# A change to a kernel

A Trainium2 kernel in raw Bass. Each change is traced through the code before it is run; then its result is given, and at the end why.

## The inputs

From the reference program:

~~~python
kernel_name = 'mk_cond_seq_d4_seqx_r8_7a886b'
~~~

The reference program's inputs, by name, type and shape:

~~~text
x: float32 [16, 128, 128]
itok_B_0_15: int32 [16]
itok_B_34_63: int32 [16]
fside_Bx16xSxS_0: float32 [16, 16, 128, 128]
itok_B_0_7: int32 [16]
itok_B_6_14: int32 [16]
mask_Bx1xSxS_bk0: bool [16, 1, 128, 128]
L0_cond_down_W: float32 [32, 128]
L0_cond_down_b: float32 [32]
L0_cond_up_W: float32 [128, 32]
L0_cond_up_b: float32 [128]
L0_cond_expert_W: float32 [16, 32, 32]
L0_cond_expert_b: float32 [16, 32]
L0_cond_domain_emb: float32 [16, 32]
L0_cond_ln_gamma: float32 [128]
L0_cond_ln_beta: float32 [128]
L1_cond_W_ada: float32 [128, 256]
L1_cond_b_ada: float32 [256]
L1_cond_Wq: float32 [128, 128]
L1_cond_bq: float32 [128]
L1_cond_Wk: float32 [128, 128]
L1_cond_bk: float32 [128]
L1_cond_Wv: float32 [128, 128]
L1_cond_bv: float32 [128]
L1_cond_Wo: float32 [128, 128]
L1_cond_bo: float32 [128]
L1_cond_W1: float32 [128, 512]
L1_cond_b1: float32 [512]
L1_cond_W2: float32 [512, 128]
L1_cond_b2: float32 [128]
L1_cond_g2: float32 [128]
L1_cond_beta2: float32 [128]
L2_cond_Wi: float32 [8, 128, 512]
L2_cond_bi: float32 [8, 512]
L2_cond_Wo: float32 [8, 512, 128]
L2_cond_bo: float32 [8, 128]
L2_cond_gamma: float32 [8, 128]
L2_cond_beta: float32 [8, 128]
L3_cond_ln_g: float32 [128]
L3_cond_ln_b: float32 [128]
L3_cond_subj_emb: float32 [32, 64]
L3_cond_hyp_w1: float32 [64, 128]
L3_cond_hyp_b1: float32 [128]
L3_cond_hyp_w2: float32 [128, 128]
L3_cond_hyp_b2: float32 [128]
L3_cond_sty_w1: float32 [128, 64]
L3_cond_sty_b1: float32 [64]
L3_cond_sty_w2: float32 [64, 256]
L3_cond_sty_b2: float32 [256]
L3_cond_router_w: float32 [128, 8]
L3_cond_exp_w1: float32 [8, 128, 512]
L3_cond_exp_b1: float32 [8, 512]
L3_cond_exp_w2: float32 [8, 512, 128]
L3_cond_exp_b2: float32 [8, 128]
~~~

## The kernel

This version passes the check below. Parts that the changes do not touch are left out, as marked.

~~~python
from contextlib import ExitStack
import numpy as np
import concourse.bass as bass
from concourse import mybir
F32, BF16 = mybir.dt.float32, mybir.dt.bfloat16
I32, U32, U8 = mybir.dt.int32, mybir.dt.uint32, mybir.dt.uint8
ALU = mybir.AluOpType
ACT = mybir.ActivationFunctionType
AX = mybir.AxisListType.X
B, S, D = 16, 128, 128
GB = 4
NG, GT = B // GB, GB * S
A0, E0 = 32, 16
H, DH = 16, 8
HQ = 4
NQ = H // HQ
# ... lines 17 to 23 stand in the diff
TWO_PI_PARTS = (6.28125, 0.0019340515136718750, 1.2556659146e-06)
ROUNDER = 12582912.0
SETUP_ID2 = 11
# ... lines 27 to 33 stand in the diff
    eng.wait_ge(sem, value)
def after_start(eng, sem, value):
    if not (isinstance(value, int) and value <= 0):
        eng.wait_ge(sem, value)
class Chain:
    def __init__(self, eng, sem, base=0):
        self.eng, self.sem, self.base, self.n = eng, sem, base, 0
    def did(self, ins):
        ins.then_inc(self.sem, 1)
        self.n += 1
    def join(self):
        self.eng.wait_ge(self.sem, self.base + self.n)
    def join_apart(self, met, met_value):
        wait_apart(self.eng, self.sem, self.base + self.n, met, met_value)
    def step(self, ins):
        self.did(ins)
        self.join()
# ... lines 51 to 54 left out
def build(nc, ctx, dram, out):
    def sb(name, shape, dt=F32):
        return ctx.enter_context(nc.sbuf_tensor(name, shape, dt))
    def sem(name):
        return ctx.enter_context(nc.semaphore(name))
    x_in = sb("x_in", [S, B, D])
    x2 = x_in
    l0_area = sb("l0_area", [128, 8192])
    xT = l0_area[:, 0:2048]
    hT = l0_area[0:A0, 2048:4096]
    eT = l0_area[0:A0 + 1, 4096:6144]
    x1 = l0_area[:, 6144:8192].rearrange("p (b d) -> p b d", b=B)
    w1e = l0_area[:, 0:4096].rearrange("p (e f) -> p e f", e=E3)
    w2e = l0_area[:, 4096:8192].rearrange("p (e c d) -> p e c d", e=E3, c=FC)
    xn1 = sb("xn1", [S, B, D])
# ... lines 70 to 73 left out
    biasx = sb("biasx", [S, GB, H, S])
    stack_area = sb("stack_area", [128, 2 * 2 * H * GT], BF16)
    qst = stack_area[:, 0:2 * H * GT].rearrange("p (r h t) -> p r h t", r=2, h=H)
    kst = stack_area[:, 2 * H * GT:].rearrange("p (r h t) -> p r h t", r=2, h=H)
# ... lines 78 to 83 left out
    combT = ff_area[0:E3, 12800:13312]
    xs_slot = ff_area[:, 13312:13824].rearrange("p (b d) -> p b d", b=GB)
# ... lines 86 to 100 stand in the diff
    wsel = sb("wsel", [A0, B, A0])
    yT = [sb(f"yT{p}", [D, GB, S]) for p in range(2)]
# ... lines 103 to 109 stand in the diff
    mres = sb("mres", [S, H])
# ... lines 111 to 113 left out
    ctxn = sb("ctxn", [S, D])
    ctx2T = sb("ctx2T", [D, S])
# ... lines 116 to 130 stand in the diff
    domb = sb("domb", [A0, B])
# ... lines 132 to 146 stand in the diff
    top = sb("top", [S, GB, 8])
    topi = sb("topi", [S, GB, 8], U32)
    topf = sb("topf", [S, GB, 8])
    gate = sb("gate", [S, 4, GB])
# ... lines 151 to 157 stand in the diff
        return ps[:, n, :].rearrange("p (a b) -> p a b", a=4)
# ... lines 159 to 171 stand in the diff
    setup_pe = sem("setup_pe")
    setup_a = sem("setup_a")
    xT_psum, xT_ready = sem("xT_psum"), sem("xT_ready")
    down_psum, gelu_ready = sem("down_psum"), sem("gelu_ready")
    exp_psum, eT_ready = sem("exp_psum"), sem("eT_ready")
    up_psum, up_read = sem("up_psum"), sem("up_read")
# ... lines 178 to 187 stand in the diff
    pv_done, ctxs_ready, ctxn_psum, ctxn_ready = (sem("pv_done"), sem("ctxs_ready"), sem("ctxn_psum"),
                                                  sem("ctxn_ready"))
    ctx2_psum, ctx2_ready, wo_psum, x2_ready = sem("ctx2_psum"), sem("ctx2_ready"), sem("wo_psum"), sem("x2_ready")
    l_act, den_v = sem("l_act"), sem("den_v")
# ... lines 192 to 202 left out
    e_logit, e_top, e_gate, e_comb, e_combT, e_cT, e_b2, e_acc = (
        sem(n) for n in ("e_logit", "e_top", "e_gate", "e_comb", "e_combT", "e_cT", "e_b2", "e_acc"))
# ... lines 205 to 242 stand in the diff
            for which, st_, pcs in ((0, qst, Q_PIECES), (1, kst, K_PIECES)):
                for c, p in enumerate(pcs):
                    sp.dma_start(st_[DH * c:DH * c + DH, par, :, :],
                                 scr[which, p, :, bass.ts(g, GT)].rearrange("(h r) t -> r h t", r=DH)
                                 ).then_inc(stack_in, 16)
        for g in range(NG):
            for which in range(2):
                store_pieces(g, which)
            if g == 0:
                sp.wait_ge(memsets, 2)
                sp.wait_ge(pieces_out[0], 16)
                sp.wait_ge(pieces_out[1], 16)
                load_stack(0, 0)
        sp.wait_ge(pieces_out[0], 16 * NG)
        sp.wait_ge(pieces_out[1], 16 * NG)
        def load_group(g):
            if not (isinstance(g, int) and g == 1):
                sp.wait_ge(scores_ready, (g - 1) * GB * NQ)
            sp.wait_ge(stack_in, g * 12 * 16)
            load_stack(g, g % 2)
            for j in range(GB):
                sp.wait_ge(xt_ready, ((g - 1) * GB + j + 1) * NQ)
# ... lines 265 to 282 left out
        def refill(g):
            for j in range(GB):
                wait_apart(sp, wo2_psum, (g - 1) * GB + j + 1, setup_v, SETUP_ID2)
                load_l2(g * GB + j, j)
            wait_apart(sp, x4_ready, g, setup_v, SETUP_ID2)
# ... lines 288 to 290 left out
        def store(g):
            sp.wait_ge(m_acc, (g + 1) * E3 * GB)
            sp.dma_start(out_rows[:, bass.ts(g, GB), :], x4[:, bass.ts(g, GB), :]).then_inc(stored, 16)
# ... lines 294 to 299 left out
        sp.wait_ge(stored, 16 * NG)
    @block.tensor
# ... lines 302 to 339 stand in the diff
            for j in range(GB):
# ... lines 341 to 355 stand in the diff
            for j in range(GB):
# ... lines 357 to 362 stand in the diff
                pe.wait_ge(yT_ready, g - 1)
# ... lines 364 to 368 left out
            for which, w in ((0, w_q), (1, w_k)):
                if g >= 1:
                    pe.wait_ge(qkf_ready, 2 * g - 1 + which)
                mm(ps[:, 2 + which, :], w[:, :], y).then_inc(qk_psum, 1)
            if g == 0:
                pe.wait_ge(up_read, NG)
            if g >= 2:
                pe.wait_ge(vy_read, g - 1)
            for j in range(GB):
                bank = 4 + 2 * (g % 2) + j // 2
# ... lines 379 to 398 stand in the diff
            for i in range(HQ):
                pe.matmul(bank4(2 + q % 2)[:, i, :], biasx[:, j, q * HQ + i, :], ident[:, :], start=(i == 0),
# ... lines 401 to 405 left out
        def values(t, j, q):
            pe.wait_ge(exp_ready, NQ * t + q + 1)
            if q == 0:
                pe.wait_ge(vaug_ready, t + 1)
# ... lines 410 to 430 left out
        def attend(t, g, j, first, last):
# ... lines 432 to 454 left out
            values(t, j, 1)
# ... lines 456 to 462 stand in the diff
        for q in range(NQ):
# ... lines 464 to 475 left out
        pe.wait_ge(exp_ready, NQ * B)
# ... lines 477 to 613 left out
    @block.scalar
# ... lines 615 to 643 stand in the diff
            act.wait_ge(yT_psum, g + 1)
            if g >= 2:
                act.wait_ge(vy_psum, g - 1)
            for j in range(GB):
                b = g * GB + j
                ins = affine(yT[g % 2][:, j, :], bank4(g % 2)[:, j, :], ada[:, 0, b:b + 1], ada[:, 1, b:b + 1])
            ins.then_inc(yT_ready, 1)
# ... lines 651 to 657 stand in the diff
            if not (isinstance(t, int) and t == 0):
                act.wait_ge(ctxn_psum, t)
            act.activation(ctxs[:, :, :], bank4(4), ACT.Copy).then_inc(ctxs_ready, 1)
        def context_turned(t):
# ... lines 662 to 664 left out
            act.activation(ctx2T[:, :], ps[:, 7, 0:128], ACT.Copy).then_inc(ctx2_ready, 1)
        def exponent(t, q):
            act.wait_ge(xt_ready, NQ * t + q + 1)
            if not (isinstance(t, int) and 4 * t + q < 2):
                act.wait_ge(pv_done, NQ * t + q - 1)
            act.activation(pT[q % 2], bank4(2 + q % 2), ACT.Exp).then_inc(exp_ready, 1)
        def attend(t, first):
# ... lines 672 to 674 left out
            if not first:
                act.wait_ge(xt_ready, NQ * t)
            act.activation(mT[:, :], ps[:, 5, 0:64].bitcast(BF16), ACT.Copy).then_inc(mT_ready, 1)
# ... lines 678 to 698 left out
        def ff_hidden(n, chunks):
            for c in chunks:
                act.wait_ge(w1_psum, FC * n + c + 1)
                act.activation(ff1T[:, c, :], ps[:, 4 + c % 2, :], ACT.Gelu_apprx_sigmoid,
                               bias=col(C_B1 + c)).then_inc(ff_ready, 1)
# ... lines 704 to 706 left out
        def l2_hidden(n, j):
# ... lines 708 to 710 left out
            for c in range(FC):
                ins = act.activation(h2T[j % 2][:, c, :], bank4(4 + j % 2)[:, c, :], ACT.Gelu,
                                     bias=bi2[:, c, bass.ds(n * GB + j, 1)])
# ... lines 714 to 723 left out
        def hidden(m, e):
            after_start(act, m_w2, m * E3 + e - 1)
            for c in range(FC):
                act.wait_ge(m_w1, FC * (m * E3 + e) + c + 1)
                act.activation(ffT[e % 2][:, c, :], ps[:, c % 2, :], ACT.Relu,
                               bias=b1e[:, e * FC + c:e * FC + c + 1]).then_inc(m_hid, 1)
# ... lines 730 to 761 left out
    def rsqrt(ch, v, var, eps, n):
# ... lines 763 to 766 left out
        for _ in range(3):
            ch.step(v.tensor_tensor(a, y, y, ALU.mult))
            ch.step(v.scalar_tensor_tensor(out=a, in0=a, scalar=-0.5, in1=ve, op0=ALU.mult, op1=ALU.mult))
            ch.step(v.scalar_tensor_tensor(out=y, in0=a, scalar=1.5, in1=y, op0=ALU.add, op1=ALU.mult))
# ... lines 771 to 777 stand in the diff
        rsqrt(ch, v, mv[:, 0:n, 1], eps, n)
    def apply_norm(v, o, i, j):
        return v.tensor_scalar(o, i, mv[:, j, 0:1], rs[:, 3, j:j + 1], ALU.subtract, ALU.mult)
# ... lines 781 to 787 stand in the diff
        ch.did(v.tensor_scalar(idf[:, 7, :], id0, -float(E0), None, ALU.add))
        ch.did(v.tensor_scalar(tmp[:, 0, :], tim, 40.0, FREQ, ALU.mult, ALU.mult))
# ... lines 790 to 812 left out
        v.wait_ge(setup_pe, 1)
        ch.did(v.tensor_copy(wsel[:, :, :], ps[0:A0, 4, :].rearrange("p (o b) -> p b o", o=A0)))
# ... lines 815 to 886 stand in the diff
                                                 -3.0e38, ALU.add, ALU.max, mx[:, j % 2, h:h + 1])
# ... lines 888 to 890 left out
            v.wait_ge(scores_read, NQ * (t + 1))
# ... lines 892 to 894 left out
            v.tensor_scalar(mp[:, 0:16], m, -1.0, None, ALU.mult).then_inc(att_v, 1)
            v.wait_ge(att_v, n + 1)
            v.scalar_tensor_tensor(out=mres[:, :], in0=m, scalar=-1.0, in1=mp[:, 0:16], op0=ALU.mult,
                                   op1=ALU.subtract).then_inc(att_v, 1)
# ... lines 899 to 901 left out
            v.tensor_tensor(mp[:, 32:48], mres[:, :], mp[:, 16:32], ALU.subtract).then_inc(mp_ready, 1)
# ... lines 903 to 929 left out
        for first, count in ((0, GB), (GB, B - GB)):
# ... lines 931 to 939 left out
        fc.step(v.scalar_tensor_tensor(out=sty[:, 0, :], in0=sty[:, 2, :], scalar=0.0, in1=sty[:, 3, :],
                                       op0=ALU.max, op1=ALU.add))
# ... lines 942 to 946 left out
        def norm4(sc, n):
# ... lines 948 to 958 left out
            v.tensor_tensor(x4[:, bass.ts(n, GB), :], r3, rows2[:, :, 2, :], ALU.add).then_inc(x4_ready, 1)
# ... lines 960 to 969 left out
        def token_norm(sc, n):
            v.wait_ge(e_hl, n + 1)
            norm_stats(sc, v, lambda j: hl[:, j, :], 1e-8)
            sl = bass.ts(n, GB)
# ... lines 974 to 976 left out
            for j in range(GB):
                ins = v.tensor_scalar(hfs[:, j, :], hl[:, j, :], rs[:, 3, j:j + 1], rs[:, 2, j:j + 1], ALU.mult, ALU.add)
                if j < GB - 1:
# ... lines 980 to 989 stand in the diff
            sc.did(v.tensor_copy(topf[:, :, :], topi[:, :, :]))
            v.tensor_tensor(gate[:, 0, :], top[:, :, 1], top[:, :, 0], ALU.subtract).then_inc(e_top, 1)
# ... lines 992 to 1001 left out
            v.tensor_tensor(combs[:, :, :], combs[:, :, :], comb2[:, :, :], ALU.add).then_inc(e_comb, 1)
            v.wait_ge(e_comb, n + 1)
            sc.step(v.tensor_copy(comb[:, bass.ts(n, GB), :], combs[:, :, :]))
        def add_bias(n):
            v.wait_ge(e_b2, n + 1)
            v.tensor_tensor(x4[:, bass.ts(n, GB), :], bank4(7), x4[:, bass.ts(n, GB), :], ALU.add).then_inc(e_acc, 1)
            v.wait_ge(e_acc, n + 1)
        def add_expert(m, e):
            v.wait_ge(m_w2, m * E3 + e + 1)
# ... lines 1011 to 1042 left out
        sc = Chain(v, side_v)
# ... lines 1044 to 1052 left out
    @block.gpsimd
    def _(pool):
# ... lines 1055 to 1109 stand in the diff
            pool.wait_ge(xs_ready, 1 if isinstance(n, int) and n == 0 else 2)
            pool.tensor_tensor(x2[:, bass.ts(n, GB), :], x2[:, bass.ts(n, GB), :],
                               rows[:, 4:5, :].to_broadcast([S, GB, D]), ALU.add).then_inc(x2b_ready, 1)
            pool.wait_ge(x2b_ready, n + 1)
        def keep_columns(n):
            pool.wait_ge(e_hfs, n + 1)
            pool.tensor_copy(hcols[:, bass.ts(n, GT)].rearrange("p (b s) -> p b s", b=GB), hfs).then_inc(e_hcols, 1)
# ... lines 1117 to 1121 left out
        with pool.Fori(2, NG) as n:
            pool.wait_ge(xs_psum, n)
            pool.tensor_copy(xs_slot, xs1[:, bass.ts(n, GB), :]).then_inc(xs_staged, 1)
# ... lines 1125 to 1131 stand in the diff
    from concourse.bass_utils import run_bass_kernel_spmd
    def arr(name):
        return np.asarray(inputs[name])
    def column(v):
        n = v.shape[0]
        if n > 128:
            return v.reshape(-1, 128).T
# ... lines 1139 to 1144 stand in the diff
    cc = np.zeros((128, 32), np.float32)
    cc[:, 0] = np.arange(128)
    cc[:, 1] = np.concatenate([freq, freq])
    cc[half:, 2] = np.float32(np.pi / 2)
# ... lines 1149 to 1184 stand in the diff
        a = np.ascontiguousarray(a)
# ... lines 1186 to 1190 left out
~~~

## The check

Each version is built for the chip and then run in the instruction-level simulator with its race detector on. The run must end, and the outputs must be finite and agree with the reference within bounds. A version can fail by a data race, a semaphore race, a deadlock, NaN or inf, wrong values, a read of memory that it has not written, or a refusal by the build. The simulator fills memory that was never written with NaN and refuses most reads of bytes that still belong to an earlier tile. The race detector takes semaphore waits and drains, with what follows from them, as order. Queue order serves between TensorE's matmuls and transposes, except in the row-tile case below; on another engine it does not order a compute instruction's write after an earlier compute instruction's read, whatever the distance. It also counts as data races, when nothing orders them, two engines on one PSUM bank and 32-partition quadrant, reads included; two matmuls from different row tiles of one tiling mode into one bank and quadrant; and two Pool instructions in which different Q7 cores both read or both write the same 16 partitions, the cores being counted from each operand's start partition. A wait on an engine's compute instruction covers its earlier compute instructions. Most reads of SBUF or PSUM bytes last written under another tensor's name are refused, padding included.

## Change 1, to the kernel above

~~~diff
--- before.py
+++ after.py
@@ -17,7 +17,9 @@
 FF, FC = 512, 4
 E2, E3 = 8, 8
 SUB, SE = 32, 64
+N_CONST, N_EARLY, N_WEIGHT = 200, 1632, 1832
 CW = 32
+C_VECTORS = 14
 MASKED = -1.0e30
 Q_PIECES = (0, 0, 1, 1, 0, 2)
 K_PIECES = (0, 1, 0, 1, 2, 0)
@@ -27,7 +29,7 @@
 SETUP_ONEHOT = 14
 SETUP_ANGLE = 22
 SETUP_WSEL = 24
-SETUP_ADA = 29
+SETUP_ADA = 28
 def wait_apart(eng, sem, value, met, met_value):
     value = value if isinstance(value, int) else eng.to_reg(value)
     eng.wait_ge(met, met_value)
@@ -86,15 +88,9 @@
     w2slot = [biasx[:, j, 0:8, :].rearrange("p a b -> p (a b)") for j in range(GB)]
     rows2 = biasx[:, :, 8:11, :]
     early = y_rows[:, :, :].rearrange("p b d -> p (b d)")
-    bi_sb = early[0:E2, 0:512]
-    w_h1 = early[0:SE, 512:640]
-    w_h2 = early[:, 640:768]
-    w_s1 = early[:, 768:832]
-    w_s2 = early[0:64, 832:1088]
-    sel_small = early[0:SUB, 1088:1216]
-    w_down = early[:, 1216:1248]
-    w_up = early[0:A0 + 1, 1248:1376]
-    w_ada = early[:, 1376:1632]
+    w_down, w_up, sel_small = early[:, 0:32], early[0:A0 + 1, 32:160], early[0:SUB, 160:288]
+    bi_sb, w_h1, w_h2 = early[0:E2, 288:800], early[0:SE, 800:928], early[:, 928:1056]
+    w_s1, w_s2, w_ada = early[:, 1056:1120], early[0:64, 1120:1376], early[:, 1376:1632]
     p_area = sb("p_area", [128, 1024])
     pT = [p_area[:, 512 * p:512 * p + 512].rearrange("p (h q) -> p h q", h=HQ) for p in range(2)]
     ew0 = p_area[0:E0 + 1, :]
@@ -103,7 +99,7 @@
     qkf = [sb(f"qkf{p}", [D, GT]) for p in range(2)]
     pieces = [sb(f"pieces{p}", [D, 3, GT], BF16) for p in range(2)]
     vaug = [sb(f"vaug{p}", [S, H, CW]) for p in range(2)]
-    mneg = [sb(f"mneg{p}", [S, S], BF16) for p in range(2)]
+    mneg = sb("mneg", [S, S])
     mask = sb("mask", [S, B, S], U8)
     msel = sb("msel", [128, H], BF16)
     mx = sb("mx", [S, 2, H])
@@ -116,15 +112,14 @@
     den = sb("den", [S, H])
     rden = sb("rden", [S, H])
     nanfix = sb("nanfix", [S, B])
-    ident = sb("ident", [128, 128])
+    packed = sb("packed", [128, N_CONST])
+    ident, cst, iota8 = packed[:, 0:128], packed[:, 128:160], packed[:, 160:168]
+    cols = packed[:, 168:200]
     identb = sb("identb", [128, 128], BF16)
-    maskedb = sb("maskedb", [128, 128], BF16)
-    cst = sb("cst", [128, 32])
     ids = sb("ids", [128, 4, B], I32)
     idf = sb("idf", [128, 8, B])
     oh = sb("oh", [128, 5, B])
     id2 = sb("id2", [1, B], I32)
-    cols = sb("cols", [128, 64])
     rows = sb("rows", [128, 5, D])
     tmp = sb("tmp", [128, 8, B])
     ada = sb("ada", [D, 2, B])
@@ -132,15 +127,10 @@
     bi2 = sb("bi2", [128, FC, B])
     sty = sb("sty", [D, 4, B])
     hyp = sb("hyp", [128, 4, B])
-    w_q = sb("w_q", [D, D])
-    w_k = sb("w_k", [D, D])
-    w_vi = sb("w_vi", [D, 2 * D])
-    w_o = sb("w_o", [D, D])
-    w_1 = sb("w_1", [D, FF])
-    w_2 = sb("w_2", [128, FC, D])
-    w_r = sb("w_r", [D, E3])
-    be2 = sb("be2", [E3, D])
-    b1e = sb("b1e", [128, E3 * FC])
+    weights = sb("weights", [128, N_WEIGHT])
+    w_q, w_k, w_vi, w_o = weights[:, 0:128], weights[:, 128:256], weights[:, 256:512], weights[:, 512:640]
+    w_1, w_2 = weights[:, 640:1152], weights[:, 1152:1664].rearrange("p (c d) -> p c d", c=FC)
+    w_r, be2, b1e = weights[:, 1664:1672], weights[0:E3, 1672:1800], weights[:, 1800:1832]
     st = sb("st", [128, B, 6])
     mv = sb("mv", [128, B, 2])
     rs = sb("rs", [128, 4, B])
@@ -151,7 +141,6 @@
     comb = sb("comb", [S, B, E3])
     comb2 = sb("comb2", [S, GB, E3])
     combs = sb("combs", [S, GB, E3])
-    iota8 = sb("iota8", [128, 8])
     ps = ctx.enter_context(nc.psum_tensor("ps", [128, 8, 512], F32))
     scr = nc.dram_tensor("qk_pieces", [2, 3, 128, B * S], BF16).ap()
     def bank4(n):
@@ -159,13 +148,13 @@
     IOTA, FREQ, PHASE, TURN = (cst[:, i:i + 1] for i in range(4))
     hsel = cst[:, 8:24]
     (C_DOWN, C_ADA0, C_ADA1, C_BQ, C_BK, C_G2, C_BETA2, C_LNG, C_LNB, C_HB1, C_HB2, C_SB1, C_SG, C_SB,
-     C_B1) = range(15)
+     C_B1) = range(C_VECTORS + 1)
     def flat(x):
         return x.rearrange("p b d -> p (b d)")
     def col(i, n=128):
         return cols[0:n, i:i + 1]
     x_loaded = [sem(f"x_loaded{g}") for g in range(NG)]
-    small_loaded = sem("small_loaded")
+    first_loaded, early_loaded, weights_loaded = sem("first_loaded"), sem("early_loaded"), sem("weights_loaded")
     bias_loaded = [sem(f"bias_loaded{j}") for j in range(GB)]
     memsets = sem("memsets")
     setup_v = sem("setup_v")
@@ -178,10 +167,10 @@
     xa_ready, x1_ready, pool_own = sem("xa_ready"), sem("x1_ready"), sem("pool_own")
     xn1_ready, yT_psum, yT_ready = sem("xn1_ready"), sem("yT_psum"), sem("yT_ready")
     qk_psum, qkf_ready, vy_psum, vy_read = sem("qk_psum"), sem("qkf_ready"), sem("vy_psum"), sem("vy_read")
-    piece1, rest1, piece2, piece3 = sem("piece1"), sem("rest1"), sem("piece2"), sem("piece3")
+    pieces_v, pieces_p, piece3 = sem("pieces_v"), sem("pieces_p"), [sem("piece3_q"), sem("piece3_k")]
     pieces_out = [sem(f"pieces_out{p}") for p in range(2)]
     stack_in = sem("stack_in")
-    vaug_ready, mneg_ready = sem("vaug_ready"), sem("mneg_ready")
+    vaug_ready, mneg_ready, bias_masked = sem("vaug_ready"), sem("mneg_ready"), sem("bias_masked")
     scores_ready, scores_read = sem("scores_ready"), sem("scores_read")
     mp_ready, mT_psum, mT_ready = sem("mp_ready"), sem("mT_psum"), sem("mT_ready")
     xt_ready, exp_ready = sem("xt_ready"), sem("exp_ready")
@@ -205,38 +194,29 @@
     m_w1, m_hid, m_w2, m_acc = (sem(n) for n in ("m_w1", "m_hid", "m_w2", "m_acc"))
     stored = sem("stored")
     block = ctx.enter_context(nc.Block())
-    small = [
-        (ident[:, :], dram["c_ident"]), (cst[:, :], dram["c_cols"]), (iota8[:, :], dram["c_iota8"].partition_broadcast(128)),
-        (ids[:, 0, :], dram["itok_B_0_15"].partition_broadcast(128)),
-        (ids[:, 1, :], dram["itok_B_34_63"].partition_broadcast(128)),
-        (ids[:, 2, :], dram["itok_B_0_7"].partition_broadcast(128)),
-        (ids[:, 3, :], dram["itok_B_6_14"].partition_broadcast(128)),
-        (ew0[0:E0, :], dram["expert_W"]), (ew0[E0:E0 + 1, :], dram["c_eye_row"]),
-        (sel_small[0:E0, 64:96], dram["expert_b"]), (sel_small[0:E0, 96:128], dram["domain_emb"]),
-        (w_down[:, :], dram["down_WT"]), (w_up[:, :], dram["up_WTb"]),
-        (cols[:, 0:C_B1 + FC], dram["cols"]), (w_ada[:, :], dram["W_ada"]),
-        (rows[:, :, :], dram["rows"].partition_broadcast(128)),
-        (w_q[:, :], dram["Wq"]), (w_k[:, :], dram["Wk"]), (w_vi[:, 0:D], dram["Wv"]), (w_vi[:, D:2 * D], dram["c_ident"]),
-        (w_o[:, :], dram["Wo"]), (w_1[:, :], dram["W1"]), (w_2[:, :, :], dram["W2"]),
-        (sel_small[0:SUB, 0:64], dram["subj_emb"]), (bi_sb[:, :], dram["bi"]),
-        (w_h1[:, :], dram["hyp_w1"]), (w_h2[:, :], dram["hyp_w2"]), (w_s1[:, :], dram["sty_w1"]),
-        (w_s2[:, :], dram["sty_w2"]), (w_r[:, :], dram["router_w"]), (be2[:, :], dram["exp_b2"]),
-        (b1e[:, :], dram["exp_b1T"]), (mask[:, :, :], dram["mask"]),
-    ]
-    N_SMALL = 16 * len(small)
+    FIRST, EARLY, WEIGHTS = 16 * 4, 16, 16 * 3
     @block.sync
     def _(sp):
         x_dram = dram["x"].rearrange("b s d -> s b d")
         def load_bias(b, j):
             sp.dma_start(biasx[:, j, :, :], dram["attn_bias"][b]).then_inc(bias_loaded[j], 16)
-        for g in range(NG):
+        def load_x(g):
             sp.dma_start(x_in[:, g * GB:(g + 1) * GB, :], x_dram[:, g * GB:(g + 1) * GB, :]).then_inc(x_loaded[g], 16)
-        for dst, src in small:
-            sp.dma_start(dst, src).then_inc(small_loaded, 16)
+        sp.dma_start(ids[:, :, :], dram["ids"].partition_broadcast(128)).then_inc(first_loaded, 16)
+        sp.dma_start(packed[:, :], dram["consts"]).then_inc(first_loaded, 16)
+        load_x(0)
+        sp.dma_start(early[:, 0:288], dram["early"][:, 0:288]).then_inc(first_loaded, 16)
+        sp.dma_start(ew0, dram["adapters"]).then_inc(first_loaded, 16)
+        for g in range(1, NG):
+            load_x(g)
+        sp.dma_start(early[:, 288:N_EARLY], dram["early"][:, 288:N_EARLY]).then_inc(early_loaded, 16)
+        sp.dma_start(rows[:, :, :], dram["rows"].partition_broadcast(128)).then_inc(weights_loaded, 16)
+        sp.dma_start(weights[:, :], dram["weights"]).then_inc(weights_loaded, 16)
+        sp.dma_start(mask[:, :, :], dram["mask"]).then_inc(weights_loaded, 16)
         for j in range(GB):
             load_bias(j, j)
         def store_pieces(g, which):
-            sp.wait_ge(piece3, 2 * g + which + 1)
+            sp.wait_ge(piece3[which], g + 1)
             sp.dma_start(scr[which, :, :, g * GT:(g + 1) * GT].rearrange("p d t -> d p t"),
                          pieces[which][:, :, :]).then_inc(pieces_out[which], 16)
         def load_stack(g, par):
@@ -302,38 +282,30 @@
     def _(pe):
         def mm(o, l, r, start=True, stop=True, **kw):
             return pe.matmul(o, l, r, start=start, stop=stop, **kw)
-        pe.wait_ge(small_loaded, N_SMALL)
+        def turn_x(g):
+            pe.wait_ge(x_loaded[g], 16)
+            if g >= 2:
+                pe.wait_ge(xT_ready, g - 1)
+            for j in range(GB):
+                ins = pe.transpose(bank4(g % 2)[:, j, :], x_in[:, g * GB + j, :], ident[:, :])
+            ins.then_inc(xT_psum, 1)
+        pe.wait_ge(first_loaded, FIRST)
+        turn_x(0)
+        turn_x(1)
         pe.wait_ge(setup_v, SETUP_ONEHOT)
         for o in range(A0):
             ins = mm(ps[0:A0, 4, o * B:(o + 1) * B], ew0[:, o * A0:(o + 1) * A0], oh[0:E0 + 1, 0, :])
         ins.then_inc(setup_pe, 1)
         mm(ps[0:A0, 5, 0:B], sel_small[0:E0, 64:96], oh[0:E0, 0, :], stop=False)
         mm(ps[0:A0, 5, 0:B], sel_small[0:E0, 96:128], oh[0:E0, 1, :], start=False).then_inc(setup_pe, 1)
-        for c in range(FC):
-            ins = mm(ps[:, 6, 32 + c * B:32 + (c + 1) * B], bi_sb[:, c * 128:(c + 1) * 128], oh[0:E2, 2, :])
-        mm(ps[0:SE, 7, 0:B], sel_small[0:SUB, 0:64], oh[0:SUB, 3, :]).then_inc(setup_pe, 1)
-        pe.wait_ge(setup_a, 1)
-        for i in range(2):
-            ins = mm(ps[:, 6, i * B:(i + 1) * B], w_ada[:, i * D:(i + 1) * D], tmp[:, 7, :])
-        ins.then_inc(setup_pe, 1)
-        for g in range(NG):
-            pe.wait_ge(x_loaded[g], 16)
-            if g >= 2:
-                pe.wait_ge(xT_ready, g - 1)
-            for j in range(GB):
-                ins = pe.transpose(bank4(g % 2)[:, j, :], x_in[:, g * GB + j, :], ident[:, :])
-            ins.then_inc(xT_psum, 1)
-        pe.wait_ge(setup_a, 2)
-        mm(ps[:, 7, 16:32], w_h1[:, :], hyp[0:SE, 0, :]).then_inc(setup_pe, 1)
+        turn_x(2)
+        turn_x(3)
         for g in range(NG):
             pe.wait_ge(xT_ready, g + 1)
             if g >= 2:
                 pe.wait_ge(gelu_ready, g - 1)
             mm(ps[0:A0, 2 + g % 2, :], w_down[:, :], xT[:, g * GT:(g + 1) * GT]).then_inc(down_psum, 1)
-        pe.wait_ge(setup_a, 3)
-        mm(ps[:, 7, 32:48], w_h2[:, :], hyp[:, 1, :]).then_inc(setup_pe, 1)
-        pe.wait_ge(setup_v, SETUP_WSEL)
-        for g in range(NG):
+        def adapt(g):
             pe.wait_ge(gelu_ready, g + 1)
             if g >= 2:
                 pe.wait_ge(eT_ready, g - 1)
@@ -341,15 +313,7 @@
                 b = g * GB + j
                 ins = mm(ps[0:A0, 4 + g % 2, j * S:(j + 1) * S], wsel[:, b, :], hT[:, b * S:(b + 1) * S])
             ins.then_inc(exp_psum, 1)
-        pe.wait_ge(setup_a, 4)
-        mm(ps[0:64, 7, 48:64], w_s1[:, :], hyp[:, 2, :]).then_inc(setup_pe, 1)
-        pe.wait_ge(setup_a, 5)
-        mm(ps[:, 7, 64:80], w_s2[:, 0:128], hyp[0:64, 3, :])
-        mm(ps[:, 7, 80:96], w_s2[:, 128:256], hyp[0:64, 3, :]).then_inc(setup_pe, 1)
-        pe.wait_ge(setup_a, 6)
-        pe.wait_ge(memsets, 1)
-        pe.wait_ge(setup_v, SETUP_ADA)
-        for g in range(NG):
+        def up(g):
             pe.wait_ge(eT_ready, g + 1)
             if g >= 2:
                 pe.wait_ge(up_read, g - 1)
@@ -357,6 +321,36 @@
                 b = g * GB + j
                 ins = mm(bank4(6 + g % 2)[:, j, :], eT[:, b * S:(b + 1) * S], w_up[:, :])
             ins.then_inc(up_psum, 1)
+        pe.wait_ge(memsets, 1)
+        pe.wait_ge(setup_v, SETUP_WSEL)
+        adapt(0)
+        adapt(1)
+        up(0)
+        adapt(2)
+        up(1)
+        pe.wait_ge(early_loaded, EARLY)
+        for c in range(FC):
+            mm(ps[:, 0, 32 + c * B:32 + (c + 1) * B], bi_sb[:, c * 128:(c + 1) * 128], oh[0:E2, 2, :])
+        mm(ps[0:SE, 1, 96:112], sel_small[0:SUB, 0:64], oh[0:SUB, 3, :]).then_inc(setup_pe, 1)
+        pe.wait_ge(setup_a, 1)
+        for i in range(2):
+            ins = mm(ps[:, 0, i * B:(i + 1) * B], w_ada[:, i * D:(i + 1) * D], tmp[:, 7, :])
+        ins.then_inc(setup_pe, 1)
+        adapt(3)
+        pe.wait_ge(setup_a, 2)
+        mm(ps[:, 1, 112:128], w_h1[:, :], hyp[0:SE, 0, :]).then_inc(setup_pe, 1)
+        up(2)
+        pe.wait_ge(setup_a, 3)
+        mm(ps[:, 1, 128:144], w_h2[:, :], hyp[:, 1, :]).then_inc(setup_pe, 1)
+        up(3)
+        pe.wait_ge(setup_a, 4)
+        mm(ps[0:64, 1, 144:160], w_s1[:, :], hyp[:, 2, :]).then_inc(setup_pe, 1)
+        pe.wait_ge(setup_a, 5)
+        mm(ps[:, 1, 160:176], w_s2[:, 0:128], hyp[0:64, 3, :])
+        mm(ps[:, 1, 176:192], w_s2[:, 128:256], hyp[0:64, 3, :]).then_inc(setup_pe, 1)
+        pe.wait_ge(setup_a, 6)
+        pe.wait_ge(setup_v, SETUP_ADA)
+        pe.wait_ge(weights_loaded, WEIGHTS)
         for g in range(NG):
             pe.wait_ge(xn1_ready, g + 1)
             if g >= 2:
@@ -379,20 +373,16 @@
                 ins = mm(ps[:, bank, (j % 2) * 256:(j % 2) * 256 + 256], yT[g % 2][:, j, :], w_vi[:, :])
             ins.then_inc(vy_psum, 1)
         def scores(tn, gn, jn, q):
-            if q == 0:
-                pe.wait_ge(mneg_ready, tn + 1)
-                if jn == 0:
-                    pe.wait_ge(stack_in, (gn + 1) * 12 * 16)
+            if q == 0 and jn == 0:
+                pe.wait_ge(stack_in, (gn + 1) * 12 * 16)
             if not (isinstance(tn, int) and 4 * tn + q < 2):
                 pe.wait_ge(scores_read, NQ * tn + q - 1)
             par = gn % 2
             for i in range(HQ):
                 h = q * HQ + i
-                mm(bank4(q % 2)[:, i, :], qst[:, par, h, jn * S:(jn + 1) * S],
-                         kst[:, par, h, jn * S:(jn + 1) * S], start=(i == 0), stop=False,
-                         skip_group_check=True)
-            mm(bank4(q % 2), maskedb[:, :], mneg[jn % 2][:, :].unsqueeze(1).to_broadcast([128, HQ, S]),
-               start=False, skip_group_check=True).then_inc(scores_ready, 1)
+                ins = mm(bank4(q % 2)[:, i, :], qst[:, par, h, jn * S:(jn + 1) * S],
+                         kst[:, par, h, jn * S:(jn + 1) * S])
+            ins.then_inc(scores_ready, 1)
         def turn(t, j, q):
             if not (isinstance(t, int) and 4 * t + q < 2):
                 pe.wait_ge(exp_ready, NQ * t + q - 1)
@@ -456,7 +446,7 @@
             turn(t, j, 3)
             values(t, j, 2)
             values(t, j, 3)
-        pe.wait_ge(memsets, 5)
+        pe.wait_ge(memsets, 4)
         pe.wait_ge(yT_ready, NG)
         pe.wait_ge(qkf_ready, 2 * NG)
         pe.wait_ge(vy_read, NG)
@@ -615,29 +605,29 @@
     def _(act):
         def affine(o, i, scale, bias):
             return act.activation(o, i, ACT.Identity, scale=scale, bias=bias)
+        act.preload_act_table(ACT.Gelu)
+        for g in range(NG):
+            act.wait_ge(xT_psum, g + 1)
+            act.activation(xT[:, g * GT:(g + 1) * GT], ps[:, g % 2, :], ACT.Copy).then_inc(xT_ready, 1)
+        for g in range(NG):
+            act.wait_ge(down_psum, g + 1)
+            act.activation(hT[:, g * GT:(g + 1) * GT], ps[0:A0, 2 + g % 2, :], ACT.Gelu,
+                           bias=col(C_DOWN, A0)).then_inc(gelu_ready, 1)
         act.wait_ge(setup_v, SETUP_ANGLE)
         act.activation(tmp[:, 6, :], tmp[:, 5, :], ACT.Sin).then_inc(l_act, 1)
         act.wait_ge(l_act, 1)
         act.activation(tmp[:, 7, :], tmp[:, 6, :], ACT.Silu).then_inc(setup_a, 1)
-        act.preload_act_table(ACT.Gelu)
         act.wait_ge(setup_pe, 3)
-        act.activation(hyp[0:SE, 0, :], ps[0:SE, 7, 0:B], ACT.Copy).then_inc(setup_a, 1)
-        for g in range(NG):
-            act.wait_ge(xT_psum, g + 1)
-            act.activation(xT[:, g * GT:(g + 1) * GT], ps[:, g % 2, :], ACT.Copy).then_inc(xT_ready, 1)
+        act.activation(hyp[0:SE, 0, :], ps[0:SE, 1, 96:112], ACT.Copy).then_inc(setup_a, 1)
         act.wait_ge(setup_pe, 5)
-        act.activation(hyp[:, 1, :], ps[:, 7, 16:32], ACT.Relu, bias=col(C_HB1)).then_inc(setup_a, 1)
-        for g in range(NG):
-            act.wait_ge(down_psum, g + 1)
-            act.activation(hT[:, g * GT:(g + 1) * GT], ps[0:A0, 2 + g % 2, :], ACT.Gelu,
-                           bias=col(C_DOWN, A0)).then_inc(gelu_ready, 1)
+        act.activation(hyp[:, 1, :], ps[:, 1, 112:128], ACT.Relu, bias=col(C_HB1)).then_inc(setup_a, 1)
         act.wait_ge(setup_pe, 6)
-        affine(hyp[:, 2, :], ps[:, 7, 32:48], 1.0, col(C_HB2)).then_inc(setup_a, 1)
+        affine(hyp[:, 2, :], ps[:, 1, 128:144], 1.0, col(C_HB2)).then_inc(setup_a, 1)
         act.wait_ge(setup_pe, 7)
-        act.activation(hyp[0:64, 3, :], ps[0:64, 7, 48:64], ACT.Relu, bias=col(C_SB1, 64)).then_inc(setup_a, 1)
+        act.activation(hyp[0:64, 3, :], ps[0:64, 1, 144:160], ACT.Relu, bias=col(C_SB1, 64)).then_inc(setup_a, 1)
         act.wait_ge(setup_pe, 8)
-        affine(sty[:, 2, :], ps[:, 7, 64:80], 1.0, col(C_SG)).then_inc(l_act, 1)
-        affine(sty[:, 1, :], ps[:, 7, 80:96], 1.0, col(C_SB)).then_inc(setup_a, 1)
+        affine(sty[:, 2, :], ps[:, 1, 160:176], 1.0, col(C_SG)).then_inc(l_act, 1)
+        affine(sty[:, 1, :], ps[:, 1, 176:192], 1.0, col(C_SB)).then_inc(setup_a, 1)
         act.wait_ge(setup_v, SETUP_ADA)
         act.preload_act_table(ACT.Exp)
         for g in range(NG):
@@ -651,7 +641,9 @@
             for which, cb, sc in ((0, C_BQ, DH ** -0.5), (1, C_BK, 1.0)):
                 act.wait_ge(qk_psum, 2 * g + which + 1)
                 if g >= 1:
-                    act.wait_ge(piece3, 2 * g - 1 + which)
+                    act.wait_ge(piece3[which], g)
+                    act.wait_ge(pieces_out[which], 16 * g)
+                affine(pieces[which][:, 0, :], ps[:, 2 + which, :], sc, col(cb))
                 affine(qkf[which][:, :], ps[:, 2 + which, :], sc, col(cb)).then_inc(qkf_ready, 1)
         def context_out(t):
             act.wait_ge(pv_done, NQ * (t + 1))
@@ -771,7 +763,7 @@
     def norm_stats(ch, v, src, eps, n=GB):
         for j in range(n):
             ch.did(v.bn_stats(st[:, j, :], src(j)))
-        ch.join_apart(small_loaded, N_SMALL)
+        ch.join_apart(first_loaded, FIRST)
         for j in range(n):
             ch.did(v.bn_aggr(mv[:, j, :], st[:, j, :]))
         ch.join()
@@ -781,7 +773,7 @@
     @block.vector
     def _(v):
         ch = Chain(v, setup_v)
-        v.wait_ge(small_loaded, N_SMALL)
+        v.wait_ge(first_loaded, FIRST)
         ch.step(v.tensor_copy(idf[:, 0:4, :], ids[:, :, :]))
         id0, tim, i2, i3 = (idf[:, i, :] for i in range(4))
         ch.did(v.tensor_scalar(idf[:, 4, :], id0, 0.0, float(E0 - 1), ALU.max, ALU.min))
@@ -815,72 +807,81 @@
         v.wait_ge(setup_pe, 2)
         ch.did(v.tensor_copy(domb[:, :], ps[0:A0, 5, 0:B]))
         assert ch.n == SETUP_WSEL, ch.n
-        v.wait_ge(setup_pe, 4)
-        ch.did(v.tensor_copy(bi2[:, :, :], ps[:, 6, 32:32 + FC * B].rearrange("p (c b) -> p c b", c=FC)))
-        ch.did(v.tensor_scalar(ada[:, 0, :], ps[:, 6, 0:B], col(C_ADA0), 1.0, ALU.add, ALU.add))
-        ch.did(v.tensor_scalar(ada[:, 1, :], ps[:, 6, B:2 * B], col(C_ADA1), None, ALU.add))
-        ch.did(v.tensor_reduce(nanfix[:, :], mask[:, :, :], AX, ALU.min))
-        ch.did(v.tensor_scalar(col(C_BQ), col(C_BQ), DH ** -0.5, None, ALU.mult))
-        ch.join()
-        assert ch.n == SETUP_ADA, ch.n
-        ch.step(v.tensor_scalar(nanfix[:, :], nanfix[:, :], 3.0e38, 3.0e38, ALU.mult, ALU.mult))
-        ch.step(v.tensor_scalar(nanfix[:, :], nanfix[:, :], 0.0, None, ALU.mult))
+        def adaptive():
+            v.wait_ge(setup_pe, 4)
+            ch.did(v.tensor_copy(bi2[:, :, :], ps[:, 0, 32:32 + FC * B].rearrange("p (c b) -> p c b", c=FC)))
+            ch.did(v.tensor_scalar(ada[:, 0, :], ps[:, 0, 0:B], col(C_ADA0), 1.0, ALU.add, ALU.add))
+            ch.did(v.tensor_scalar(ada[:, 1, :], ps[:, 0, B:2 * B], col(C_ADA1), None, ALU.add))
+            ch.did(v.tensor_scalar(col(C_BQ), col(C_BQ), DH ** -0.5, None, ALU.mult))
+            assert ch.n == SETUP_ADA, ch.n
+        def all_masked():
+            v.wait_ge(weights_loaded, WEIGHTS)
+            ch.step(v.tensor_reduce(nanfix[:, :], mask[:, :, :], AX, ALU.min))
+            ch.step(v.tensor_scalar(nanfix[:, :], nanfix[:, :], 3.0e38, 3.0e38, ALU.mult, ALU.mult))
+            ch.step(v.tensor_scalar(nanfix[:, :], nanfix[:, :], 0.0, None, ALU.mult))
         lc = Chain(v, l0_v)
-        for g in range(NG):
+        def domain_bias(g):
             v.wait_ge(exp_psum, g + 1)
             v.tensor_tensor(eT[0:A0, g * GT:(g + 1) * GT].rearrange("p (b s) -> p b s", b=GB),
                             ps[0:A0, 4 + g % 2, :].rearrange("p (b s) -> p b s", b=GB),
                             domb[:, g * GB:(g + 1) * GB].unsqueeze(2).to_broadcast([A0, GB, S]),
                             ALU.add).then_inc(eT_ready, 1)
-        def l0_first(g):
+        def norms(g):
+            first = list(range(g * GB, (g + 1) * GB)) if g < NG else []
+            second = list(range((g - 1) * GB, g * GB)) if g else []
+            if first:
+                v.wait_ge(up_psum, g + 1)
+                v.tensor_tensor(x1[:, first[0]:first[0] + GB, :], bank4(6 + g % 2), x_in[:, first[0]:first[0] + GB, :],
+                                ALU.add).then_inc(up_read, 1)
+                v.wait_ge(up_read, g + 1)
+            if second:
+                v.wait_ge(x1_ready, g)
+            both = first + second
+            norm_stats(lc, v, lambda j: x1[:, both[j], :], 1e-5, len(both))
+            for j, b in enumerate(both):
+                ins = apply_norm(v, xn1[:, b, :], x1[:, b, :], j)
+                if j == len(first) - 1:
+                    ins.then_inc(xa_ready, 1)
+                elif j == len(both) - 1:
+                    ins.then_inc(xn1_ready, 1)
+                else:
+                    lc.did(ins)
+        def project_in(g):
             sl = slice(g * GB, (g + 1) * GB)
-            v.wait_ge(up_psum, g + 1)
-            v.tensor_tensor(x1[:, sl, :], bank4(6 + g % 2), x_in[:, sl, :], ALU.add).then_inc(up_read, 1)
-            v.wait_ge(up_read, g + 1)
-            norm_stats(lc, v, lambda j: x1[:, g * GB + j, :], 1e-5)
-            for j in range(GB):
-                ins = apply_norm(v, xn1[:, g * GB + j, :], x1[:, g * GB + j, :], j)
-            ins.then_inc(xa_ready, 1)
-            v.wait_ge(xa_ready, g + 1)
-        def l0_second(g):
-            v.wait_ge(x1_ready, g + 1)
-            norm_stats(lc, v, lambda j: x1[:, g * GB + j, :], 1e-5)
-            for j in range(GB):
-                ins = apply_norm(v, xn1[:, g * GB + j, :], x1[:, g * GB + j, :], j)
-                if j < GB - 1:
-                    lc.did(ins)
-            ins.then_inc(xn1_ready, 1)
-        def project_in(g):
-            for which in range(2):
-                v.wait_ge(qkf_ready, 2 * g + which + 1)
-                if g:
-                    v.wait_ge(pieces_out[which], 16 * g)
-                v.tensor_copy(pieces[which][:, 0, :], qkf[which][:, :]).then_inc(piece1, 1)
-                v.wait_ge(rest1, 2 * g + which + 1)
-                v.tensor_copy(pieces[which][:, 1, :], qkf[which][:, :]).then_inc(piece2, 1)
-            sl = slice(g * GB, (g + 1) * GB)
+            v.wait_ge(qkf_ready, 2 * g + 1)
+            whole, p = qkf[0][:, :], pieces[0]
+            pc.step(v.tensor_tensor(whole, whole, p[:, 0, :], ALU.subtract))
+            pc.step(v.tensor_copy(p[:, 1, :], whole))
+            v.tensor_tensor(p[:, 2, :], whole, p[:, 1, :], ALU.subtract).then_inc(piece3[0], 1)
             v.wait_ge(vy_psum, g + 1)
             b0 = 4 + 2 * (g % 2)
             vy = ps[:, b0:b0 + 2, :].rearrange("p n (j c) -> p (n j) c", j=2)
             lc.did(v.tensor_tensor(v_rows[:, sl, :], vy[:, :, 0:D], rows[:, 2:3, :].to_broadcast([S, GB, D]), ALU.add))
             v.tensor_tensor(y_rows[:, sl, :], vy[:, :, D:2 * D], rows[:, 3:4, :].to_broadcast([S, GB, D]),
                             ALU.add).then_inc(vy_read, 1)
-        for g in range(NG):
-            l0_first(g)
-            if g:
-                l0_second(g - 1)
+        pc = Chain(v, pieces_v)
+        domain_bias(0)
+        domain_bias(1)
+        norms(0)
+        domain_bias(2)
+        adaptive()
+        domain_bias(3)
+        norms(1)
+        norms(2)
         project_in(0)
-        l0_second(NG - 1)
-        for g in range(1, NG):
-            project_in(g)
-        v.wait_ge(memsets, 6)
+        norms(3)
+        project_in(1)
+        norms(4)
+        project_in(2)
+        all_masked()
+        project_in(3)
+        v.wait_ge(memsets, 5)
         NATT = 3
         def attend(t, j, first):
             for q in range(NQ):
                 if q == 0:
-                    g1 = (t - j + GB)
-                    v.wait_ge(bias_loaded[j], 4 * g1)
-                wait_apart(v, scores_ready, NQ * t + q + 1, small_loaded, N_SMALL)
+                    v.wait_ge(bias_masked, t + 1)
+                wait_apart(v, scores_ready, NQ * t + q + 1, first_loaded, FIRST)
                 for i in range(HQ):
                     h = q * HQ + i
                     ins = v.tensor_tensor_reduce(biasx[:, j, h, :], bank4(q % 2)[:, i, :], biasx[:, j, h, :], 1.0,
@@ -980,10 +981,10 @@
                     sc.did(ins)
             ins.then_inc(e_hfs, 1)
         def pick(sc, n):
-            wait_apart(v, e_logit, n + 1, small_loaded, N_SMALL)
+            wait_apart(v, e_logit, n + 1, first_loaded, FIRST)
             for j in range(GB):
                 sc.did(v.max(top[:, j, :], ps[:, 7, j * E3:(j + 1) * E3]))
-            sc.join_apart(small_loaded, N_SMALL)
+            sc.join_apart(first_loaded, FIRST)
             for j in range(GB):
                 sc.did(v.max_index(topi[:, j, :], top[:, j, :], ps[:, 7, j * E3:(j + 1) * E3]))
             sc.join()
@@ -1055,55 +1056,59 @@
         ms = Chain(pool, memsets)
         ms.step(pool.memset(l0_area[32:33, 4096:6144], 1.0))
         ms.step(pool.memset(stack_area[:, :].bitcast(U32), 0))
-        pool.wait_ge(small_loaded, N_SMALL)
+        pool.wait_ge(first_loaded, FIRST)
         ms.step(pool.tensor_copy(identb[:, :], ident[:, :]))
-        ms.step(pool.tensor_scalar(maskedb[:, :], ident[:, :], MASKED, None, ALU.mult))
         ms.step(pool.tensor_copy(msel[:, :], hsel))
         ms.step(pool.memset(mp[:, :], 0.0))
         for p in range(2):
             ms.step(pool.memset(vaug[p][:, :, :], 0.0))
             ms.step(pool.memset(vaug[p][:, :, DH:DH + 1], 1.0))
-        po = Chain(pool, pool_own)
-        for g in range(2 * NG):
-            if g < NG:
-                pool.wait_ge(xa_ready, g + 1)
-                sl = slice(g * GB, (g + 1) * GB)
-                po.step(pool.tensor_tensor(x1[:, sl, :], xn1[:, sl, :], rows[:, 0:1, :].to_broadcast([S, GB, D]), ALU.mult))
-                pool.tensor_tensor(x1[:, sl, :], x1[:, sl, :], rows[:, 1:2, :].to_broadcast([S, GB, D]),
-                                   ALU.add).then_inc(x1_ready, 1)
-                pool.wait_ge(x1_ready, g + 1)
-            else:
-                for which in range(2):
-                    k = 2 * (g - NG) + which
-                    pool.wait_ge(piece1, k + 1)
-                    pool.tensor_tensor(qkf[which][:, :], qkf[which][:, :], pieces[which][:, 0, :],
-                                       ALU.subtract).then_inc(rest1, 1)
-                    pool.wait_ge(rest1, k + 1)
-                    pool.wait_ge(piece2, k + 1)
-                    pool.tensor_tensor(pieces[which][:, 2, :], qkf[which][:, :], pieces[which][:, 1, :],
-                                       ALU.subtract).then_inc(piece3, 1)
-                    pool.wait_ge(piece3, k + 1)
-        pool.wait_ge(memsets, 10)
+        pool.wait_ge(weights_loaded, WEIGHTS)
+        po, pk = Chain(pool, pool_own), Chain(pool, pieces_p)
+        def scale_x1(g):
+            pool.wait_ge(xa_ready, g + 1)
+            sl = slice(g * GB, (g + 1) * GB)
+            po.step(pool.tensor_tensor(x1[:, sl, :], xn1[:, sl, :], rows[:, 0:1, :].to_broadcast([S, GB, D]), ALU.mult))
+            pool.tensor_tensor(x1[:, sl, :], x1[:, sl, :], rows[:, 1:2, :].to_broadcast([S, GB, D]),
+                               ALU.add).then_inc(x1_ready, 1)
+            pool.wait_ge(x1_ready, g + 1)
+        def key_pieces(g):
+            pool.wait_ge(qkf_ready, 2 * g + 2)
+            whole, p = qkf[1][:, :], pieces[1]
+            pk.step(pool.tensor_tensor(whole, whole, p[:, 0, :], ALU.subtract))
+            pk.step(pool.tensor_copy(p[:, 1, :], whole))
+            pool.tensor_tensor(p[:, 2, :], whole, p[:, 1, :], ALU.subtract).then_inc(piece3[1], 1)
+            pool.wait_ge(piece3[1], g + 1)
+        scale_x1(0)
+        scale_x1(1)
+        scale_x1(2)
+        key_pieces(0)
+        scale_x1(3)
+        for g in range(1, NG):
+            key_pieces(g)
         pool.wait_ge(vy_read, NG)
-        def mask_score(t, j, early):
-            if not early:
-                pool.wait_ge(scores_ready, NQ * (t - 1))
-            pool.tensor_copy(mneg[j % 2][:, :], mask[:, bass.ds(t, 1), :].rearrange("p a k -> p (a k)")
-                             ).then_inc(mneg_ready, 1)
-            pool.wait_ge(mneg_ready, t + 1)
+        def mask_bias(t, j):
+            pool.tensor_copy(mneg[:, :], mask[:, bass.ds(t, 1), :].rearrange("p a k -> p (a k)")).then_inc(mneg_ready, 1)
+            pool.wait_ge(mneg_ready, 2 * t + 1)
+            pool.tensor_scalar(mneg[:, :], mneg[:, :], MASKED, None, ALU.mult).then_inc(mneg_ready, 1)
+            pool.wait_ge(mneg_ready, 2 * t + 2)
+            pool.wait_ge(bias_loaded[j], 4 * (t - j + GB))
+            pool.tensor_tensor(biasx[:, j, :, :], biasx[:, j, :, :], mneg[:, :].unsqueeze(1).to_broadcast([S, H, S]),
+                               ALU.add).then_inc(bias_masked, 1)
+            pool.wait_ge(bias_masked, t + 1)
         def values(t, j, early):
             if not early:
                 pool.wait_ge(pv_done, NQ * (t - 1))
             pool.tensor_copy(vaug[j % 2][:, :, 0:DH],
                              v_rows[:, bass.ds(t, 1), :].rearrange("p a (h r) -> p (a h) r", h=H)).then_inc(vaug_ready, 1)
             pool.wait_ge(vaug_ready, t + 1)
-        mask_score(0, 0, True)
+        mask_bias(0, 0)
         for j in range(1, GB):
-            mask_score(j, j, j < 2)
+            mask_bias(j, j)
             values(j - 1, j - 1, j < 3)
         with pool.Fori(1, NG) as g:
             for j in range(GB):
-                mask_score(g * GB + j, j, False)
+                mask_bias(g * GB + j, j)
                 values(g * GB + j - 1, (j - 1) % GB, False)
         values(B - 1, B - 1, False)
         def residual_bias(n):
@@ -1125,7 +1130,6 @@
             pool.wait_ge(xs_staged, n - 1)
             residual_bias(n)
             keep_columns(n)
-CONSTS = ["c_ident", "c_cols", "c_iota8", "c_eye_row"]
 OUT_SHAPE = (B, S, D)
 def kernel(**inputs):
     import concourse.bacc as bacc
@@ -1139,6 +1143,9 @@
         c = np.zeros((128, 1), v.dtype)
         c[:n, 0] = v
         return c
+    def beside(*arrays):
+        return np.concatenate([np.concatenate([a, np.zeros((128 - a.shape[0], a.shape[1]), a.dtype)], 0)
+                               for a in arrays], 1)
     l0, l1, l2, l3 = "L0_cond_", "L1_cond_", "L2_cond_", "L3_cond_"
     half = D // 2
     freq = np.exp(np.arange(half, dtype=np.float32) * np.float32(-np.log(10000.0) / (half - 1))).astype(np.float32)
@@ -1149,36 +1156,35 @@
     cc[half:, 3] = 0.25
     for p in range(3):
         cc[p * H:(p + 1) * H, 8:8 + H] = np.eye(H)
+    vectors = beside(*[column(c) for c in (
+        arr(l0 + "down_b"), arr(l1 + "b_ada")[:D], arr(l1 + "b_ada")[D:], arr(l1 + "bq"), arr(l1 + "bk"),
+        arr(l1 + "g2"), arr(l1 + "beta2"), arr(l3 + "ln_g"), arr(l3 + "ln_b"), arr(l3 + "hyp_b1"),
+        arr(l3 + "hyp_b2"), arr(l3 + "sty_b1"), arr(l3 + "sty_b2")[:D], arr(l3 + "sty_b2")[D:], arr(l1 + "b1"))],
+        np.zeros((128, 32 - (C_VECTORS + FC)), np.float32))
     data = {
         "x": arr("x"),
         "attn_bias": arr("fside_Bx16xSxS_0").transpose(0, 2, 1, 3),
         "mask": np.ascontiguousarray(arr("mask_Bx1xSxS_bk0")[:, 0].transpose(1, 0, 2)),
-        "expert_W": arr(l0 + "expert_W").reshape(E0, A0 * A0),
-        "expert_b": arr(l0 + "expert_b"), "domain_emb": arr(l0 + "domain_emb"),
-        "down_WT": arr(l0 + "down_W").T,
-        "up_WTb": np.concatenate([arr(l0 + "up_W").T, arr(l0 + "up_b")[None]], 0),
-        "W_ada": arr(l1 + "W_ada"), "Wq": arr(l1 + "Wq"), "Wk": arr(l1 + "Wk"), "Wv": arr(l1 + "Wv"),
-        "Wo": arr(l1 + "Wo"), "W1": arr(l1 + "W1"),
-        "W2": arr(l1 + "W2").reshape(FC, 128, D).transpose(1, 0, 2),
-        "subj_emb": arr(l3 + "subj_emb"), "bi": arr(l2 + "bi"),
-        "hyp_w1": arr(l3 + "hyp_w1"), "hyp_w2": arr(l3 + "hyp_w2"), "sty_w1": arr(l3 + "sty_w1"),
-        "sty_w2": arr(l3 + "sty_w2"), "router_w": arr(l3 + "router_w"), "exp_b2": arr(l3 + "exp_b2"),
-        "exp_b1T": arr(l3 + "exp_b1").reshape(E3 * FC, 128).T,
+        "ids": np.stack([arr("itok_B_0_15"), arr("itok_B_34_63"), arr("itok_B_0_7"), arr("itok_B_6_14")], 0),
+        "consts": beside(np.eye(128, dtype=np.float32), cc, np.tile(np.arange(8, dtype=np.float32), (128, 1)), vectors),
+        "adapters": np.concatenate([arr(l0 + "expert_W").reshape(E0, A0 * A0),
+                                    np.eye(A0, dtype=np.float32).reshape(1, -1)], 0),
+        "early": beside(
+            arr(l0 + "down_W").T, np.concatenate([arr(l0 + "up_W").T, arr(l0 + "up_b")[None]], 0),
+            beside(arr(l3 + "subj_emb"), arr(l0 + "expert_b"), arr(l0 + "domain_emb")),
+            arr(l2 + "bi"), arr(l3 + "hyp_w1"), arr(l3 + "hyp_w2"), arr(l3 + "sty_w1"), arr(l3 + "sty_w2"),
+            arr(l1 + "W_ada")),
+        "weights": beside(
+            arr(l1 + "Wq"), arr(l1 + "Wk"), arr(l1 + "Wv"), np.eye(128, dtype=np.float32), arr(l1 + "Wo"),
+            arr(l1 + "W1"), arr(l1 + "W2").reshape(FC, 128, D).transpose(1, 0, 2).reshape(128, FC * D),
+            arr(l3 + "router_w"), arr(l3 + "exp_b2"), arr(l3 + "exp_b1").reshape(E3 * FC, 128).T),
         "exp_w1": arr(l3 + "exp_w1"),
         "exp_w2": arr(l3 + "exp_w2").reshape(E3, FC, 128, D).transpose(2, 0, 1, 3),
         "l2_w": np.concatenate([arr(l2 + "Wi"), arr(l2 + "Wo").reshape(E2, FC, 128, D).transpose(0, 2, 1, 3)
                                 .reshape(E2, 128, FC * D)], 2),
         "l2_rows": np.stack([arr(l2 + "bo"), arr(l2 + "gamma"), arr(l2 + "beta")], 1),
         "rows": np.stack([arr(l0 + "ln_gamma"), arr(l0 + "ln_beta"), arr(l1 + "bv"), arr(l1 + "bo"), arr(l1 + "b2")], 0),
-        "cols": np.concatenate([column(c) for c in (
-            arr(l0 + "down_b"), arr(l1 + "b_ada")[:D], arr(l1 + "b_ada")[D:], arr(l1 + "bq"), arr(l1 + "bk"),
-            arr(l1 + "g2"), arr(l1 + "beta2"), arr(l3 + "ln_g"), arr(l3 + "ln_b"), arr(l3 + "hyp_b1"),
-            arr(l3 + "hyp_b2"), arr(l3 + "sty_b1"), arr(l3 + "sty_b2")[:D], arr(l3 + "sty_b2")[D:], arr(l1 + "b1"))], 1),
-        "c_ident": np.eye(128, dtype=np.float32), "c_cols": cc,
-        "c_iota8": np.arange(8, dtype=np.float32), "c_eye_row": np.eye(A0, dtype=np.float32).reshape(1, -1),
     }
-    for name in ("itok_B_0_15", "itok_B_34_63", "itok_B_0_7", "itok_B_6_14"):
-        data[name] = arr(name)
     nc = bacc.Bacc("TRN2", target_bir_lowering=False, num_devices=1)
     arrays, aps = {}, {}
     for name, a in data.items():
~~~

### Trace

1. The diff, in order.
- Constants: `N_CONST`, `N_EARLY`, `N_WEIGHT` and `C_VECTORS` are added; `SETUP_ADA` goes from 29 to 28.
- `early` views are repacked. `mneg` becomes one fp32 tensor; `maskedb` goes.
- `packed` holds `ident`, `cst`, `iota8` and `cols`; `weights` holds `w_q` to `b1e`.
- `small_loaded` splits into `first_loaded`, `early_loaded` and `weights_loaded`. `piece1/rest1/piece2` become `pieces_v/pieces_p`; `piece3` becomes a pair; `bias_masked` is new.
- Sync: fewer, larger loads.
- TensorE: the setup chain is interleaved with `turn_x`, `adapt` and `up`; hypernetwork results move from banks 6 and 7 to 0 and 1; the mask matmul leaves `scores`; `memsets` 5 becomes 4.
- ScalarE: reordered, and it writes piece 0.
- Vector: `adaptive`, `all_masked`, `domain_bias`, `norms`, new `project_in`, new call order; `memsets` 6 becomes 5.
- Pool: `scale_x1`, `key_pieces`, `mask_bias`.
- Host: packed arrays.

2. Do the packed widths agree? Early: 32+128+128+512+128+128+64+256+256 = 1632. Weights: 128+128+256+128+512+512+8+128+32 = 1832. Consts: 128+32+8+32 = 200, where the vectors are 14 columns, 4 for `b1`, and 32-(14+4) = 14 zeros. `beside` pads each piece to 128 rows, in the order of the device slices. These agree.

3. Do the load counts match? `first_loaded` gets `ids`, `packed`, `early[:, 0:288]` and `ew0`: 4 × 16 = 64 = `FIRST`. `weights_loaded` gets `rows`, `weights` and `mask`: 48. `early_loaded` gets one: 16. Each wait is on the full total, so partial DMA increments cannot satisfy it. `sel_small` is columns 160:288, inside the first part, so its read for the domain embedding after `FIRST` is covered.

4. Do the setup numbers hold? `SETUP_WSEL` is 24. `adaptive` adds `bi2`, `ada` twice and `C_BQ`, giving 28. The three `all_masked` steps raise `setup_v` later, and only Vector increments it. `setup_pe` gives 1 for wsel, 2 for domb, 3 for the subject row, 4 for ada, and 5 to 8 for the chain, as the ScalarE and Vector waits expect.

5. Does moving to banks 0 and 1 collide with the `xT` copies? TensorE passes `xT_ready` 1 to 4 before any `down_psum` is complete, so ScalarE has read both banks four times in all. ScalarE reads only bank 1 in the chain, each time before TensorE passes the matching `setup_a`. Vector reads bank 0 in `adaptive`, while TensorE writes banks 1, 5, 6 and 7. The later attention transposes in bank 0 come after `pe.wait_ge(setup_v, SETUP_ADA)` and `setup_a` 6. No overlap is left.

6. Banks 4 to 7 in the adapters: `adapt(0)` overwrites bank 4 after `SETUP_WSEL`, where Vector has copied wsel and domb. `adapt(2)` waits for `eT_ready` 1 and `adapt(3)` for 2. `up(2)` waits for `up_read` 1 and `up(3)` for 2. Reuse is ordered.

7. Does the interleave of the setup make progress? Vector does `domain_bias(0)`, `domain_bias(1)`, `norms(0)` on `up_psum` 1, `domain_bias(2)` on `exp_psum` 3, `adaptive` on `setup_pe` 4, and `domain_bias(3)` on `exp_psum` 4. TensorE issues adapt 0, adapt 1, up 0, adapt 2, up 1, the early matmuls and adapt 3. `adapt(3)` needs only `eT_ready` 2. `norms(1)` then takes `up_psum` 2 and `x1_ready` 1, gives `up_read` 2 and `xn1_ready` 1, and lets `up(3)` go. `norms(2)` takes `up_psum` 3, and gives `up_read` 3 and `xn1_ready` 2. Progress holds to here.

8. Are `st`, `mv` and `rs` safe across `norms` calls, given that the last apply goes uncounted in `lc`? Each next call first waits for a later Vector completion (`up_read`), or for `pc` steps in the case of `norms(4)`. A wait on an engine's compute instruction covers its earlier compute instructions, so that closes it.

9. Next comes Vector's `project_in(0)`, which stands before `norms(3)`. It waits `qkf_ready` 1, then does its three piece operations, then `v.wait_ge(vy_psum, g + 1)`, that is 1. Who raises `vy_psum`? The only printed place is TensorE's `ins.then_inc(vy_psum, 1)` at the end of the `w_vi` matmuls for group 0.

10. What must TensorE pass before that? It has done `up(3)` and the setup waits. In group 0 it passes `xn1_ready` 1 (from `norms(1)`), transposes, and issues the q and k matmuls. ScalarE gives `yT_ready` and `qkf_ready` for group 0 with no previous group to wait for. Then an unchanged passage lies between the hunks: `if g == 0:` followed by `pe.wait_ge(up_read, NG)`. NG is 4, so `up_read` must reach 4.

11. Who brings `up_read` to 4? The increment is in `norms`, under `if first:`, once for each g below 4. Before `project_in(0)`, the calls `norms(0)`, `norms(1)` and `norms(2)` have run, so the value is 3. The fourth increment is in `norms(3)`, printed right after `project_in(0)`. The queue is in order and the wait is on Vector itself, so `norms(3)` cannot issue.

12. Could the line have moved with the changes? The hunk at old line 357 ends at 362, `if g >= 2:`; the next starts at 379, `ins = mm(ps[:, bank, ...`. Old lines 363 to 378 are outside every hunk, and the `up_read` wait is inside them. In the old Vector order, all four `l0_first` calls preceded `project_in(0)`, so 4 was reached. The new order breaks this: TensorE waits for `up_read` 4 with 3 present, and Vector waits for `vy_psum` 1 with 0 present.

13. Remaining places, briefly. Pool's `scale_x1(2)` needs `xa_ready` 3, which `norms(2)` gives; `key_pieces(0)` can finish; `scale_x1(3)` waits for `xa_ready` 4 and joins the stall. `mask_bias` raises `mneg_ready` twice per t, and its waits are 2t+1 and 2t+2. The constant -1.0e30 stays finite when added. Memset counts 4 and 5 drop by the removed `maskedb` step.

14. Weighing: everything before `project_in(0)` traces as ordered. The circle between `vy_psum` 1 and `up_read` 4 does not depend on timing and is reached in the first projection group. The forecast is a run that does not end.

Verdict before the run: it deadlocks (chance of passing: 3 in 100).

### Result

The version deadlocked.

~~~text
DeadlockException: Deadlock detected!
simulate(): machine quiescent with 38 timeline(s) still parked — deadlock:
  core 0 I-3989: parked on SemWait { wait: SyncWait { sync_type: semaphore, id: 127, ant_name: Some("yT_psum"), wait_mode: sem_ge_imm, wait_value: Some(2), wait_reg: None }, receive_overhead_ns: 8 }
  core 0 I-5027: parked on SemWait { wait: SyncWait { sync_type: semaphore, id: 131, ant_name: Some("vy_psum"), wait_mode: sem_ge_imm, wait_value: Some(1), wait_reg: None }, receive_overhead_ns: 7 }
  core 0 I-6928: parked on SemWait { wait: SyncWait { sync_type: semaphore, id: 123, ant_name: Some("xa_ready"), wait_mode: sem_ge_imm, wait_value: Some(4), wait_reg: None }, receive_overhead_ns: 35 }
[cut]
~~~

## Trying a fix

Steps 9 to 12 found it: Vector's parked `vy_psum` 1 is `project_in(0)`; Pool's `xa_ready` 4 needs `norms(3)` behind it. Group 0 writes banks 4 and 5; only group 1 needs `up_read` 4, for banks 6 and 7. Moving the wait keeps the new Vector order.

~~~diff
--- before.py
+++ after.py
@@ -365,5 +365,5 @@
                     pe.wait_ge(qkf_ready, 2 * g - 1 + which)
                 mm(ps[:, 2 + which, :], w[:, :], y).then_inc(qk_psum, 1)
-            if g == 0:
+            if g == 1:
                 pe.wait_ge(up_read, NG)
             if g >= 2:
~~~

Group 0 can raise `vy_psum` to 1, so `norms(3)` follows and brings `up_read` to 4 before `project_in(1)` needs group 1. The early write to banks 4 and 5 is ordered by `eT_ready` 4, passed in `up(3)`; banks 6 and 7 keep their wait. The remaining risk is a fault in attention, the new masking or left-out lines that the deadlock hid. That risk looks small. Chance of passing: 86 in 100.

The patched version passed the check.

The run confirms that the deadlock is gone and the check passes with the wait in group 1; it does not show a chip's behaviour, as the patched version was not run on one. The patch cures the fault and gives up no part of the change. Calling `norms(3)` before `project_in(0)` would also break the circle, since `up_psum` 4 and `x1_ready` 3 need no projection, but it would give up part of the new Vector order.

## Why change 1 failed

The deciding rule, from the code, is that a wait can be met only by an increment that is not queued behind it, directly or through another engine's wait. In the passing kernel all four `l0_first` calls preceded `project_in(0)`, and that order kept the full-total wait in group 0 harmless. A chip would hang too: the hang page of the Trainium skill names unsatisfiable semaphore waits as a cause. Not run on a chip.

The trace in hindsight. The forecast was right, and steps 9 to 12 decided it. The result bears out step 13's stall of Pool at `xa_ready` 4, and the pass of the patched version bears out the account of the circle.

Step 5 is false in "TensorE passes `xT_ready` 1 to 4 before any `down_psum` is complete". The `w_down` loop starts once `turn_x(3)` has passed `xT_ready` 2, and its group 0 matmul needs no more than that, so `down_psum` can be 1 before `xT_ready` 3. The bank conclusion stands, since all four waits precede the reuse of banks 0 and 1. Step 7's "`adapt(3)` needs only `eT_ready` 2" is too narrow: it also waits for `gelu_ready` 4 and stands behind the `early_loaded` and `setup_a` 1 waits, all of which are met, so the progress it claims holds.

To carry over. When calls on one engine are reordered so that phases interleave, recount every wait that those calls' increments serve, unchanged lines included, against the increments queued before the reordered engine's first wait that can be met only behind it.
